# A change to a kernel

A Trainium2 kernel in Tile for eight cores. Each change is traced through the code before it is run; then its result is given, and at the end why.

## The inputs

From the reference program:

~~~python
kernel_name = 'mk_macaron_d1_jaxref_r8_a52be8'
_drawn_inputs = setup_float32
def setup_float32(seed: int=0):
    np.random.seed(seed)
    _w = jnp.asarray
    def _L0_attn_setup():
        import jax, jax.numpy as jnp
        import numpy as np
        E = 256
        H = 3
        key = jax.random.key(0)
        ks = jax.random.split(key, 6)
        B, N = (4, 256)
        x = jax.random.normal(ks[0], (B, N, E), dtype=jnp.float32)
        Wq = jax.random.normal(ks[1], (H, E, E), dtype=jnp.float32) * 0.02
        Wk = jax.random.normal(ks[2], (H, E, E), dtype=jnp.float32) * 0.02
        Wv = jax.random.normal(ks[3], (H, E, E), dtype=jnp.float32) * 0.02
        fc_w = jax.random.normal(ks[4], (E, E), dtype=jnp.float32) * 0.02
        fc_b = jax.random.normal(ks[5], (E,), dtype=jnp.float32) * 0.02
        return {'x': x, 'Wq': Wq, 'Wk': Wk, 'Wv': Wv, 'fc_w': fc_w, 'fc_b': fc_b}
    _L0_attn_in = _L0_attn_setup()
    def _L0_ffn_setup():
        import jax, jax.numpy as jnp
        import numpy as np
        B, S, H = (1, 128, 256)
        F = 128
        E = 16
        K = 2
        NS = 1
        ROUTE_SCALE = 1.0
        key = jax.random.key(0)
        ks = jax.random.split(key, 8)
        def w(k, shape, fan_in):
            return jax.random.normal(k, shape, jnp.float32) * fan_in ** (-0.5)
        return {'hidden_states': jax.random.normal(ks[0], (B, S, H), jnp.float32), 'gate_w': w(ks[1], (H, E), H), 'expert_bias': jnp.zeros((E,), jnp.float32), 'shared_gate_w': w(ks[2], (H, F * NS), H), 'shared_up_w': w(ks[3], (H, F * NS), H), 'shared_down_w': w(ks[4], (F * NS, H), F * NS), 'experts_gate_up': w(ks[5], (E, H, 2 * F), H), 'experts_down': w(ks[6], (E, F, H), F)}
    _L0_ffn_in = _L0_ffn_setup()
    _d = {'L0_attn_x': _L0_attn_in['x'], 'L0_attn_Wq': _L0_attn_in['Wq'], 'L0_attn_Wk': _L0_attn_in['Wk'], 'L0_attn_Wv': _L0_attn_in['Wv'], 'L0_attn_fc_w': _L0_attn_in['fc_w'], 'L0_attn_fc_b': _L0_attn_in['fc_b'], 'L0_ffn_gate_w': _L0_ffn_in['gate_w'], 'L0_ffn_expert_bias': _L0_ffn_in['expert_bias'], 'L0_ffn_shared_gate_w': _L0_ffn_in['shared_gate_w'], 'L0_ffn_shared_up_w': _L0_ffn_in['shared_up_w'], 'L0_ffn_shared_down_w': _L0_ffn_in['shared_down_w'], 'L0_ffn_experts_gate_up': _L0_ffn_in['experts_gate_up'], 'L0_ffn_experts_down': _L0_ffn_in['experts_down']}
    _x0 = _d['L0_attn_x']
    _d['L0_attn_x'] = jax.random.normal(jax.random.fold_in(jax.random.key(0), 1), (4, 512, 256), dtype=_x0.dtype)
    del _x0
    return _d
def setup_float32(seed=0):
    import zlib
    import numpy as np
    out = dict(_drawn_inputs(seed))
    spreads = {'L0_ffn_expert_bias': (0.0, 0.1)}
    factors = {'L0_attn_Wq': 8.0,
     'L0_attn_Wk': 8.0,
     'L0_attn_Wv': 6.719,
     'L0_attn_fc_w': 7.094,
     'L0_attn_fc_b': 4.942}
    for name, (base, spread) in spreads.items():
        noise = np.random.default_rng([zlib.crc32(name.encode()), seed]).standard_normal(out[name].shape)
        drawn = base * np.exp(spread * noise) if base else spread * noise
        out[name] = jnp.asarray(drawn.astype(out[name].dtype))
    for name, factor in factors.items():
        out[name] = (out[name] * factor).astype(out[name].dtype)
    return out
def setup_inputs():
    return {k: jnp.asarray(v).astype(jnp.bfloat16) for k, v in setup_float32(0).items()}
~~~

## The kernel

This version passes the check below.

~~~python
import concourse.bass as bass
import concourse.tile as tile
from concourse import mybir
from concourse.masks import make_identity
from concourse.libnrt import PhysicalAddress, logical_to_physical_core_id, get_dma_mask_from_physical
BF = mybir.dt.bfloat16
F32 = mybir.dt.float32
I32 = mybir.dt.int32
AF = mybir.ActivationFunctionType
ALU = mybir.AluOpType
AX = mybir.AxisListType
POOL = mybir.EngineType.Pool
SP = mybir.EngineType.SP
NE = 16
NH = 3
LN_SET = "natural_log_exp_and_others"
SILU_SET = "silu_and_others"
EXP_SET = "exp_and_others"
PR = {
    "cb1": [103.2, 67.0], "B": [143.2], "u1": [-3.5, 99.1], "wg": [4.8], "dn": [1.6], "ln2": [155.1, 81.3], "M": [168.4, 220.1], "Z": [5.3, 12.2],
    "Ze": [82.1, 90.7], "S": [11.2, 70.2], "mx": [79.8, 155.7], "ex": [41.7, 164.2], "rc": [-15.2, 183.0], "V": [142.8, 145.0], "vv": [164.0, 210.3],
    "AV": [128.4, 142.1], "ev": [94.0, -3.0], "AVo": [214.9, 182.1], "x2": [-53.1, 245.2], "ln3": [21.7, 143.7], "rt2": [41.7, -28.6],
    "n1": [2, 6], "n2": [4, 0], "xt": [130.0, 7.0],
    "cb2": [151.3, 156.4], "u2": [144.2, 161.9],
}
LANES = (0x001F, 0x03E0, 0xFC00)
def input_shard_spec():
    return {
        "L0_attn_x": ("core_a", ("core_b", "hbm"), None),
        "L0_attn_Wk": (None, None, "core_b"),
        "L0_attn_Wq": (None, None, "hbm"),
        "L0_attn_Wv": (None, None, "core_b"),
        "L0_attn_fc_w": ("hbm", None),
    }
class Ps:
    def __init__(self, n=1):
        self.n, self.users, self.banks = n, [], None
        self.left, self.last = 0, 0.0
class Op:
    pass
class Scheduler:
    LAT = {"pe": 0.2, "act": 0.16, "dve": 0.14, "pool": 0.1}
    def __init__(self, nbanks):
        self.ops, self.nbanks = [], nbanks
    def op(self, eng, fn, deps=(), prio=0, alloc=(), ps=(), at=0.0):
        o = Op()
        o.alts, o.fn, o.prio, o.at = eng, fn, prio, at
        o.deps = [d if isinstance(d, tuple) else (d, 0.0) for d in deps if d is not None]
        o.alloc = list(alloc)
        o.start = None
        o.idx = len(self.ops)
        o.need = sum(p.n for p in o.alloc)
        o.psums = list(alloc) + list(ps)
        for p in o.psums:
            p.users.append(o)
            p.left += 1
        self.ops.append(o)
        return o
    def after(self, o, dep):
        o.deps.append((dep, 0.0))
    def solve(self):
        for o in self.ops:
            o.wait = len(o.deps)
            o.outs = []
            o.at_eng = {}
        for o in self.ops:
            for d, x in o.deps:
                d.outs.append((o, x))
        live = [o for o in self.ops if o.wait == 0]
        free = {}
        bank = [(0.0, None)] * self.nbanks
        done = 0
        while done < len(self.ops):
            ts = []
            for t, p in bank:
                if p is None:
                    ts.append(t)
                elif p.left == 0:
                    ts.append(p.last + 0.2)
            ts.sort()
            cand, blocked = [], []
            for o in live:
                need = o.need
                best = None
                for eng, cost in o.alts:
                    s = max(o.at_eng.get(eng, o.at), free.get(eng, 0.0))
                    if need:
                        if len(ts) < need:
                            blocked.append((o.prio, s))
                            continue
                        if ts[need - 1] > s:
                            blocked.append((o.prio, s))
                            s = ts[need - 1]
                    if best is None or s + cost < best[0] + best[2] - 1e-9:
                        best = (s, eng, cost)
                if best:
                    cand.append((best[0], o.prio, o.idx, o, best[1], best[2]))
            ok = [c for c in cand if not c[3].need or not any(p < c[1] and r <= c[0] for p, r in blocked)] or cand
            assert ok, "no instruction can be placed"
            t0 = min(c[0] for c in ok)
            first = min((c for c in ok if c[0] <= t0 + 1e-9), key=lambda c: (c[1], c[2]))
            s, _, _, o, eng, cost = min((c for c in ok if c[4] == first[4] and c[0] <= t0 + (0.2 if c[1] < 10 else 0.05)), key=lambda c: (c[1], c[2]))
            if eng == "pe" and s < 5.0:
                cost *= 1.6
            o.start, o.end, o.eng = s, s + cost, eng
            free[eng] = s + cost
            for p in o.alloc:
                p.banks = []
                for i in sorted(range(self.nbanks), key=lambda i: bank[i][0] if bank[i][1] is None else (bank[i][1].last + 0.2 if bank[i][1].left == 0 else 1e9)):
                    if len(p.banks) < p.n:
                        p.banks.append(i)
                        bank[i] = (s, p)
            for p in o.psums:
                p.left -= 1
                p.last = max(p.last, o.end)
            live.remove(o)
            done += 1
            for u, x in o.outs:
                u.wait -= 1
                for e, _ in u.alts:
                    u.at_eng[e] = max(u.at_eng.get(e, u.at), o.end + x + (0.0 if eng == e == "pe" else self.LAT[eng]))
                if u.wait == 0:
                    live.append(u)
        self.ops.sort(key=lambda o: (o.start, o.idx))
        return self.ops
    def fill(self, eng, cost, fn, margin):
        held = [[] for _ in range(self.nbanks)]
        for o in self.ops:
            for p in o.alloc:
                for b in p.banks:
                    held[b].append((o.start - 0.3, max(u.end for u in p.users) + 0.3))
        mine = [o for o in self.ops if o.eng == eng]
        for a, b in zip(mine, mine[1:]):
            n = int((b.start - a.end - margin) / cost)
            free = [k for k in range(self.nbanks) if all(e <= a.end or s >= b.start for s, e in held[k])]
            for i in range(n if free else 0):
                o = Op()
                o.alts, o.prio, o.deps, o.alloc, o.idx, o.eng = [], 999, [], [], a.idx, eng
                o.start = a.end + i * cost
                o.end = o.start + cost
                o.fn = lambda g, k=free[-1]: fn(g, k)
                self.ops.append(o)
        self.ops.sort(key=lambda o: (o.start, o.idx))
def kernel(tc, ins, outs):
    nc = tc.nc
    out = outs[0]
    with (
        tc.sbuf_pool(name="sb", bufs=1) as sb,
        tc.psum_pool(name="pp", bufs=1) as pp,
        tc.manual_schedule(),
    ):
        n_tiles = [0]
        def T(shape, dt=BF, name="t"):
            n_tiles[0] += 1
            return sb.tile(shape, dt, name=f"{name}{n_tiles[0]}")
        banks = [pp.tile([128, 512], F32, name=f"b{i}") for i in range(8)]
        S = Scheduler(8)
        EN = {"pe": nc.tensor, "act": nc.scalar, "dve": nc.vector, "pool": nc.gpsimd}
        def view(p, i=0, dt=F32):
            ap = banks[p.banks[i]][:]
            return ap if dt == F32 else ap.bitcast(dt)
        arr = {}
        clock = [0.97, 0.6]
        def load(dst, src, key, kb):
            nc.sync.dma_start(out=dst, in_=src)
            clock[1] += 0.379
            clock[0] = max(clock[0], clock[1]) + kb / 330.0
            arr[key] = clock[0] + 0.95
        xs = T([128, 2, 256])
        gw = T([128, 2, NE])
        wq, wk, wv = (T([128, NH, 2, 128]) for _ in range(3))
        fcw = T([128, 256])
        gu_w = T([128, NE, 2, 256])
        dn_w = T([128, NE, 256])
        sg_w, su_w = T([128, 2, 128]), T([128, 2, 128])
        sd_w = T([128, 256])
        bias_bf = T([128, NE])
        fcb_bf = T([128, 256])
        for t in range(2):
            load(xs[:, t], ins["L0_attn_x"][t], ("x", t), 60)
        nc.scalar.preload_act_table_set(LN_SET)
        def load_gu(e, n):
            load(gu_w[:, e : e + n], ins["L0_ffn_experts_gate_up"][e : e + n].rearrange("e (p k) f -> p e k f", p=128), None, 131 * n)
            for q in range(n):
                arr["gu", e + q] = arr[None]
        def load_dn(e, n):
            load(dn_w[:, e : e + n], ins["L0_ffn_experts_down"][e : e + n].rearrange("e p f -> p e f"), None, 65.5 * n)
            for q in range(n):
                arr["dn", e + q] = arr[None]
        load_gu(0, 2)
        load(sg_w[:], ins["L0_ffn_shared_gate_w"][:, :].rearrange("(p k) f -> p k f", k=2), "sg", 65.5)
        load(gw[:], ins["L0_ffn_gate_w"][:, :].rearrange("(p k) e -> p k e", k=2), "gw", 37)
        load(su_w[:], ins["L0_ffn_shared_up_w"][:, :].rearrange("(p k) f -> p k f", k=2), "su", 65.5)
        load_gu(2, 2)
        load(bias_bf[:], ins["L0_ffn_expert_bias"][:].rearrange("(o e) -> o e", o=1).broadcast_to([128, NE]), "bias", 19)
        load_gu(4, 2)
        load(sd_w[:], ins["L0_ffn_shared_down_w"][:, :], "sd", 65.5)
        load_gu(6, 2)
        load_dn(0, 4)
        load_gu(8, 2)
        load_gu(10, 2)
        load_dn(4, 4)
        load_gu(12, 2)
        load_gu(14, 2)
        load_dn(8, 4)
        load_dn(12, 4)
        for name, w in (("wk", wk), ("wq", wq)):
            load(w[:], ins["L0_attn_W" + name[1]][:, :, :].rearrange("h (p k) e -> p h k e", k=2), name, 196)
        load(fcw[:], ins["L0_attn_fc_w"][:, :], "fcw", 65.5)
        load(wv[:], ins["L0_attn_Wv"][:, :, :].rearrange("h (p k) e -> p h k e", k=2), "wv", 196)
        load(fcb_bf[:], ins["L0_attn_fc_b"][:].rearrange("(o e) -> o e", o=1).broadcast_to([128, 256]), "fcb", 64)
        ident = T([128, 128], name="ident")
        eps = T([128, 1], F32)
        ones = T([128, 128])
        warm = T([128, 256])
        nc.vector.memset(warm[:], 0.0)
        make_identity(nc, ident[:])
        nc.gpsimd.memset(eps[:], 1e-5)
        nc.gpsimd.memset(ones[:], 1.0)
        gwh = T([128, 2, NE])
        c4 = T([128, 2, 2, 4, 32])
        tie = T([128, NE], F32)
        bias2 = T([128, 2, NE], F32)
        nc.gpsimd.memset(c4[:], 0.0)
        for e in range(NE):
            nc.gpsimd.memset(tie[:, e : e + 1], -e * 2.0**-22)
        o_gwh = S.op([("pool", 0.25)], lambda g: g.tensor_scalar(gwh[:], gw[:], 0.5, None, op0=ALU.mult), prio=0, at=arr["gw"] + 0.1)
        o_bias = [S.op([("pool", 0.17)], lambda g, t=t: g.tensor_tensor(bias2[:, t], tie[:], bias_bf[:], op=ALU.add), prio=1, at=arr["bias"] + 0.1) for t in range(2)]
        xg = [T([128, 4, 2, 128], name="xg") for t in range(2)]
        rcv = [T([128, 4, 256], name="rcv") for t in range(2)]
        mT = T([128, 2, 2, NH * 128], name="mT")
        bT = T([128, 2, 2, NH * 128], name="bT")
        gath = [T([128, 8, 256], name="gath") for t in range(2)]
        def dve(cost, fn, deps, prio, ps=(), at=0.0):
            return S.op([("dve", cost)], fn, deps, prio, ps=ps, at=at)
        def pol(fn, deps, prio, cost=0.12):
            return S.op([("pool", cost)], fn, deps, prio)
        def act(cost, fn, deps, prio, ps=(), at=0.0):
            return S.op([("act", cost)], fn, deps, prio, ps=ps, at=at)
        def pe(cols, fn, deps, prio, alloc=(), ps=(), at=0.0):
            return S.op([("pe", cols / 1950.0)], fn, deps, prio, alloc=alloc, ps=ps, at=at)
        def evac(dst, src, n, deps, prio, p, mul=None, engs="ad", bf=False):
            extra = 0.09 if mul is not None and not isinstance(mul, float) else 0.0
            alts = []
            if "a" in engs:
                alts.append(("act", 0.055 + n * 0.00083 + extra))
            if "d" in engs:
                alts.append(("dve", (0.065 + n * 0.00052) if bf and mul is None else 0.065 + n * 0.00104 + extra * 0.7))
            def fn(g):
                if g is nc.scalar:
                    g.copy(dst, src()) if mul is None else g.mul(dst, src(), mul)
                else:
                    g.tensor_copy(dst, src()) if mul is None else g.tensor_scalar(dst, src(), mul, None, op0=ALU.mult)
            return S.op(alts, fn, deps, prio, ps=[p])
        def tpose(srcs, dst, deps, prio, engs="ad", at=0.0):
            p = Ps()
            n = len(srcs)
            def fn(g):
                for i, s in enumerate(srcs):
                    g.transpose(view(p, 0, BF)[:, 128 * i : 128 * i + 128], s, ident[:])
            o = pe(128 * n, fn, deps, prio, alloc=[p], at=at)
            return evac(dst, lambda: view(p, 0, BF)[:, 0 : 128 * n].rearrange("p (k n) -> p k n", n=128), 128 * n, [o], prio, p, engs=engs, bf=True)
        def halves(ap):
            return [ap[:, 0:128], ap[:, 128:256]]
        def evenodd(ap):
            v = ap.rearrange("p (n k) -> p k n", k=2)
            return [v[:, 0], v[:, 1]]
        def newton(mv, y, deps, prio):
            ve, nv, tt = T([128, 1], F32), T([128, 1], F32), T([128, 1], F32)
            a = S.op([("dve", 0.07), ("pool", 0.18)], lambda g: g.tensor_scalar(ve[:], mv[:, 1:2], 1e-5, None, op0=ALU.add), deps, prio)
            b = S.op([("dve", 0.07), ("pool", 0.15)], lambda g: g.tensor_scalar(y[:].bitcast(I32), ve[:].bitcast(I32), -0.5, 1597463007.0, op0=ALU.mult, op1=ALU.add), [a], prio)
            c = S.op([("dve", 0.07), ("pool", 0.18)], lambda g: g.tensor_scalar(nv[:], ve[:], -0.5, None, op0=ALU.mult), [a], prio)
            for _ in range(2):
                t = S.op([("dve", 0.19), ("pool", 0.315)], lambda g: g.tensor_scalar(tt[:], y[:], y[:], nv[:], op0=ALU.mult, op1=ALU.mult), [b, c], prio)
                b = S.op([("dve", 0.13), ("pool", 0.235)], lambda g: g.tensor_scalar(y[:], tt[:], 1.5, y[:], op0=ALU.add, op1=ALU.mult), [t], prio)
            return b
        def ln_act(mv, y, deps, prio):
            lv = T([128, 1], F32)
            a = act(0.19, lambda g: g.activation(lv[:], mv[:, 1:2], AF.Ln, bias=eps[:]), deps, prio)
            return act(0.1, lambda g: g.activation(y[:], lv[:], AF.Exp, scale=-0.5), [a], prio)
        def layernorm(src, dst, deps, prio, table=None, split=halves):
            st, mv, y, xn = T([128, 6], F32), T([128, 2], F32), T([128, 1], F32), T([128, 256])
            a = dve(0.335, lambda g: g.bn_stats(st[:], src), deps, prio)
            b = dve(0.075, lambda g: g.bn_aggr(mv[:], st[:]), [a], prio)
            r = ln_act(mv, y, [b, table], prio) if table else newton(mv, y, [b], prio)
            x = dve(0.325, lambda g: g.tensor_scalar(xn[:], src, mv[:, 0:1], y[:], op0=ALU.subtract, op1=ALU.mult), [r], prio)
            return tpose(split(xn[:]), dst, [x], prio), r
        def select(th, sgn, f, ts, deps, prio):
            sc, sel, w = (T([128, 2, NE], F32) for _ in range(3))
            m8, den, rec = T([128, 2, 8], F32), T([128, 2], F32), T([128, 2], F32)
            sl = slice(ts[0], ts[-1] + 1)
            a = dve(0.08, lambda g: g.tensor_scalar(sc[:, sl], th[:, sl], 0.5 * sgn, 0.5, op0=ALU.mult, op1=ALU.add), deps, prio)
            b = dve(0.1, lambda g: g.tensor_tensor(sel[:, sl], sc[:, sl], bias2[:, sl], op=ALU.add), [a] + o_bias, prio)
            m = [dve(0.085, lambda g, t=t: g.max(m8[:, t], sel[:, t]), [b], prio) for t in ts]
            ws = [
                dve(
                    0.15,
                    lambda g, t=t: g.scalar_tensor_tensor(w[:, t], sel[:, t], m8[:, t, 1:2], sc[:, t], op0=ALU.is_ge, op1=ALU.mult, accum_out=den[:, t : t + 1]),
                    [m[i]],
                    prio,
                )
                for i, t in enumerate(ts)
            ]
            d = dve(0.07, lambda g: g.tensor_scalar(den[:, sl], den[:, sl], 1e-20, None, op0=ALU.add), ws, prio)
            r = dve(0.075, lambda g: g.reciprocal(rec[:, sl], den[:, sl]), [d], prio)
            return [
                dve(
                    0.163,
                    lambda g, t=t: g.tensor_scalar(c4[:, f, t, :, 0:NE], w[:, t].unsqueeze(1).to_broadcast([128, 4, NE]), rec[:, t : t + 1], None, op0=ALU.mult),
                    [r],
                    prio,
                )
                for t in ts
            ]
        def broadcast_comb(f, t, cB, deps, prio, direct=0, width=4):
            cT = T([128, 1, 128])
            o = tpose([c4[:, f, t].rearrange("p a b -> p (a b)")], cT[:], deps, prio)
            res = []
            for half in range(4 // width):
                p = Ps(width)
                def fn(g, p=p, half=half):
                    for r in range(4):
                        for q in range(width):
                            i = width * half + q
                            g.matmul(
                                view(p, q)[:, 128 * r : 128 * r + 128],
                                ident[32 * i : 32 * i + 16, 36 * i + r : 36 * i + r + 1].to_broadcast([16, 128]),
                                cT[32 * i : 32 * i + 16, 0],
                                start=True,
                                stop=True,
                            )
                m = pe(730, fn, [o], prio + 0.01 * half, alloc=[p])
                for q in range(width):
                    i = width * half + q
                    if half < direct:
                        res.append((m, p, q))
                    else:
                        res.append(evac(cB[:, 4 * i : 4 * i + 4, t], lambda q=q, p=p: view(p, q).rearrange("p (r n) -> p r n", r=4), 512, [m], prio + 0.002 * i, p))
            return res
        class Unit:
            pass
        def gate_up(kind, e, t, xT_, deps, prio, table, by_tanh):
            u = Unit()
            u.kind, u.e, u.t = kind, e, t
            p = Ps()
            n = u.n = 128 if kind == "s" else 256
            def fn(g):
                ps = view(p).rearrange("p (a n) -> p a n", a=2)
                for half in range(2):
                    if kind == "p":
                        for q in range(2):
                            for k in range(2):
                                g.matmul(ps[:, half, 128 * q : 128 * q + 128], gu_w[:, e + q, k, 128 * half : 128 * half + 128], xT_[:, k], start=k == 0, stop=k == 1)
                    else:
                        for k in range(2):
                            lhs = (su_w if half else sg_w)[:, k] if e < 0 else gu_w[:, e, k, 128 * half : 128 * half + 128]
                            g.matmul(ps[:, half, 0:n], lhs, xT_[:, k], start=k == 0, stop=k == 1)
            at = arr["su"] if e < 0 else arr["gu", e + 1 if kind == "p" else e]
            o = pe(4 * n, fn, deps, prio, alloc=[p], at=at)
            s, u.g = None if by_tanh else T([128, n]), T([128, n])
            c = 0.065 + n * 0.00106
            if by_tanh:
                th, s2 = T([128, n], F32), T([128, n], F32)
                o = act(0.055 + n * 0.00083, lambda g: g.activation(th[:], view(p)[:, 0:n], AF.Tanh, scale=0.5), [o, table], prio, ps=[p])
                o = dve(c, lambda g: g.scalar_tensor_tensor(s2[:], th[:], 1.0, view(p)[:, 0:n], op0=ALU.add, op1=ALU.mult), [o], prio, ps=[p])
                u.og = dve(c, lambda g: g.scalar_tensor_tensor(u.g[:], s2[:], 0.5, view(p)[:, 256 : 256 + n], op0=ALU.mult, op1=ALU.mult), [o], prio, ps=[p])
            else:
                o = act(0.055 + n * 0.00083, lambda g: g.activation(s[:], view(p)[:, 0:n], AF.Silu), [o, table], prio, ps=[p])
                u.og = dve(c, lambda g: g.tensor_tensor(u.g[:], s[:], view(p)[:, 256 : 256 + n], op=ALU.mult), [o], prio, ps=[p])
            u.oa = o
            u.by_tanh = by_tanh
            u.h, u.oh, u.prio = u.g, u.og, prio
            return u
        def weigh(u, cB, src):
            u.h = T([128, 256])
            b = src[u.e // 4]
            if isinstance(b, tuple):
                m, p, i = b
                c = 128 * (u.e % 4)
                u.oh = dve(0.336, lambda g: g.tensor_tensor(u.h[:], u.g[:], view(p, i)[:, c : c + 256], op=ALU.mult), [u.og, m], u.prio + PR["wg"][0], ps=[p])
            else:
                u.oh = S.op(
                    [("dve", 0.205), ("pool", 0.63)],
                    lambda g: g.tensor_tensor(u.h[:].rearrange("p (a b) -> p a b", a=2), u.g[:].rearrange("p (a b) -> p a b", a=2), cB[:, u.e : u.e + 2, u.t], op=ALU.mult),
                    [u.og, b],
                    u.prio + PR["wg"][0],
                )
        def down(u, t, acc, prev, first, last, alloc):
            def fn(g):
                a = view(acc)[:, 0:256]
                if u.kind == "p":
                    for q in range(2):
                        g.matmul(a, u.h[:, 128 * q : 128 * q + 128], dn_w[:, u.e + q], start=first and q == 0, stop=last and q == 1)
                else:
                    q = t if u.kind == "c" else 0
                    g.matmul(a, u.h[:, 128 * q : 128 * q + 128], sd_w[:] if u.e < 0 else dn_w[:, u.e], start=first, stop=last)
            at = arr["sd"] if u.e < 0 else arr["dn", u.e + 1 if u.kind == "p" else u.e]
            return pe(512 if u.kind == "p" else 256, fn, [u.oh, prev], u.prio + PR["dn"][0], alloc=[acc] if alloc else [], ps=[] if alloc else [acc], at=at)
        def chain_down(units, t, acc):
            prev = None
            units = units[1:3] + units[:1] + units[3:]
            for i, u in enumerate(units):
                prev = down(u, t, acc, prev, i == 0, i == len(units) - 1, i == 0)
            return prev
        with tc.collective(
            replica_groups=[list(range(8))],
            shared_outs=[xg[0][:], xg[1][:], rcv[0][:], rcv[1][:], gath[0][:], gath[1][:], mT[:], bT[:]],
            sems=9,
        ) as cc:
            def send_group(dst, srcs, s):
                for arm in tc.SwitchCoreId([POOL], n=256):
                    par = arm.node_id_4 & 1
                    lg = arm.logical % 128
                    ts = []
                    for j in range(1, 4):
                        ph = PhysicalAddress.from_phys(logical_to_physical_core_id(lg ^ j, par, trn_type="TRN2"))
                        ts.append(bass.RemoteDMATransfer(dma_engine_mask=LANES[j - 1], src=srcs[j - 1], dst=bass.Dst(dst[:, j], rid=ph.rid, pnc=ph.pnc, write_sem=cc.sems[s].sem)))
                    cc.remote_dma_fused(ts, local_sem=cc.sems[8])
                cc.wait_inc(cc.sems[s], 16, acquire=[dst[:, 1:4]])
            def send_block(dst, src, s):
                for arm in tc.SwitchCoreId([POOL], n=256):
                    par = arm.node_id_4 & 1
                    lg = arm.logical % 128
                    q = lg % 4
                    to = [PhysicalAddress.from_phys(logical_to_physical_core_id(lg ^ j, par, trn_type="TRN2")) for j in range(4)]
                    d = dst[:, q // 2, q % 2]
                    cc.remote_dma_fused(
                        [bass.RemoteDMATransfer(dma_engine_mask=0xFFFF, src=src, dsts=[bass.Dst(d, rid=ph.rid, pnc=ph.pnc, write_sem=cc.sems[s].sem) for ph in to])],
                        local_sem=cc.sems[8],
                    )
                cc.wait_inc(cc.sems[s], 64, acquire=[dst[:]])
            def send_root(g, src, s, last):
                for arm in tc.SwitchCoreId([POOL], n=256):
                    par = arm.node_id_4 & 1
                    lg = arm.logical % 128
                    r = lg % 8
                    root = PhysicalAddress.from_phys(logical_to_physical_core_id(lg - r, par, trn_type="TRN2"))
                    mask = lambda ph: get_dma_mask_from_physical(ph % 128, root.phys % 128)
                    if r:
                        cc.remote_dma(g[:, r], src, remote_sem=cc.sems[s], pid=root.pnc, routing_id=root.rid, dma_engine_mask=mask(arm.pa.phys), local_sem=cc.sems[8])
                    else:
                        tot = sum(bin(mask(logical_to_physical_core_id(lg + j, par, trn_type="TRN2"))).count("1") for j in range(1, 8))
                        cc.wait_inc(cc.sems[s], tot, acquire=[g[:, 1:8]])
                    if last:
                        own = bin(mask(arm.pa.phys)).count("1") if r else 0
                        cc.wait_inc(cc.sems[8], 6 * 16 + 2 * own, block_collective=True)
            pw = Ps()
            for i in range(8):
                pe(262, lambda g: g.matmul(view(pw)[:, 0:256], warm[:, 0:128], warm[:], start=True, stop=True), [], -10, alloc=[] if i else [pw], ps=[pw] if i else [], at=0.2)
            for i in range(5):
                pe(256, lambda g: g.matmul(view(pw)[:, 0:256], warm[:, 0:128], warm[:], start=True, stop=True), [], 60, ps=[pw], at=2.7)
            xT = T([128, 2, 256])
            o_xT = []
            for t in range(2):
                p = Ps()
                o_xT.append(None)
                def fn(g, t=t, p=p):
                    for k in range(2):
                        g.transpose(view(p, 0, BF)[:, 128 * k : 128 * k + 128], evenodd(xs[:, t])[k], ident[:])
                o = pe(256, fn, [], 0, alloc=[p], at=arr["x", t])
                o_xT[t] = evac(xT[:, :, 128 * t : 128 * t + 128], lambda p=p: view(p, 0, BF)[:, 0:256].rearrange("p (k n) -> p k n", n=128), 256, [o], 0, p, engs="d" if t else "a", bf=True)
            st1, mv1, lv1, rs1 = T([128, 2, 6], F32), T([128, 2, 2], F32), T([128, 2], F32), T([128, 2], F32)
            ag = []
            for t in range(2):
                a = dve(0.335, lambda g, t=t: g.bn_stats(st1[:, t], xs[:, t]), [], -1, at=arr["x", t])
                ag.append(dve(0.075, lambda g, t=t: g.bn_aggr(mv1[:, t], st1[:, t]), [a], -1))
            o_rs = []
            for t in range(2):
                a = act(0.19, lambda g, t=t: g.activation(lv1[:, t : t + 1], mv1[:, t, 1:2], AF.Ln, bias=eps[:]), [ag[t]], -1)
                o_rs.append(act(0.1, lambda g, t=t: g.activation(rs1[:, t : t + 1], lv1[:, t : t + 1], AF.Exp, scale=-0.5), [a], -1))
            o_silu1 = act(1.283, lambda g: g.preload_act_table_set(SILU_SET), o_rs, -1)
            xnT1 = T([128, 2, 256])
            o_xn = []
            for t in range(2):
                xn = T([128, 256])
                a = dve(0.256, lambda g, t=t, xn=xn: g.tensor_scalar(xn[:], xs[:, t], mv1[:, t, 0:1], rs1[:, t : t + 1], op0=ALU.subtract, op1=ALU.mult), [o_rs[t]], -1)
                o_xn.append(tpose(evenodd(xn[:]), xnT1[:, :, 128 * t : 128 * t + 128], [a], -1, engs="d"))
            pl = Ps()
            def fn(g):
                lg = view(pl)[:, 0:48].rearrange("p (a e) -> p a e", a=3)
                for k in range(2):
                    g.matmul(lg[:, 2], ones[:], gwh[:, k], start=k == 0, stop=k == 1)
                for t in range(2):
                    for k in range(2):
                        g.matmul(lg[:, t], xT[:, k, 128 * t : 128 * t + 128], gwh[:, k], start=k == 0, stop=k == 1)
            o = pe(150, fn, o_xT + [o_gwh], 0, alloc=[pl])
            cs, nl, th1 = T([128, NE], F32), T([128, 2, NE], F32), T([128, 2, NE], F32)
            a = dve(0.08, lambda g: g.tensor_copy(cs[:], view(pl)[:, 32:48]), [o], 0, ps=[pl])
            o_th = []
            for t in range(2):
                b = dve(0.146, lambda g, t=t: g.scalar_tensor_tensor(nl[:, t], cs[:], mv1[:, t, 0:1], view(pl)[:, 16 * t : 16 * t + 16], op0=ALU.mult, op1=ALU.subtract), [a, ag[t]], 0, ps=[pl])
                o_th.append(act(0.2, lambda g, t=t: g.activation(th1[:, t], nl[:, t], AF.Tanh, scale=rs1[:, t : t + 1]), [b, o_silu1], 0))
            cB1 = T([128, NE, 2, 128], name="cB")
            o_c4 = select(th1, -1.0, 0, [0, 1], o_th, 0)
            o_cB1 = [broadcast_comb(0, t, cB1, [o_c4[t]], PR["cb1"][t], width=2 if t else 4) for t in range(2)]
            def weight_product(dst, wa, rhs, scale, deps, prio, at, sem):
                part = T([128, NH * 128])
                p = Ps()
                def fn(g):
                    for h in range(NH):
                        for k in range(2):
                            g.matmul(view(p)[:, 128 * h : 128 * h + 128], wa[:, h, k], rhs(k, h), start=k == 0, stop=k == 1)
                o = pe(768, fn, deps, prio, alloc=[p], at=at)
                o = evac(part[:], lambda: view(p)[:, 0:384], 384, [o], prio, p, mul=scale)
                return (S.op([("pool", 0.5)], lambda g: send_block(dst, part[:], sem), [o], prio), 2.3)
            o_bT = weight_product(bT, wk, lambda k, h: wq[:, h, k], 1.0 / 16, [], PR["B"][0], arr["wq"], 7)
            us = [[], []]
            KINDS = [("s", -1)] + [("p", e) for e in range(0, NE, 2)]
            o_exp = act(1.283, lambda g: g.preload_act_table_set(EXP_SET), [], PR["xt"][0])
            for t in range(2):
                for i, (kind, e) in enumerate(KINDS):
                    late = i >= len(KINDS) - PR["n1"][t]
                    u = gate_up(kind, e, t, xnT1[:, :, 128 * t : 128 * t + 128], [o_xn[t]], PR["u1"][t] + 2 * i, o_exp if late else o_silu1, late)
                    if e >= 0:
                        weigh(u, cB1, o_cB1[t])
                    if not late:
                        S.after(o_exp, u.oa)
                    us[t].append(u)
            for o in o_th:
                S.after(o_exp, o)
            x1, x1b, x2 = (T([128, 2, 256], F32) for _ in range(3))
            acc1 = [Ps(), Ps()]
            o_a1 = [chain_down(us[t], t, acc1[t]) for t in range(2)]
            o_own, o_xg, o_x1b = [], [], []
            for t in range(2):
                a = dve(0.335, lambda g, t=t: g.scalar_tensor_tensor(x1[:, t], view(acc1[t])[:, 0:256], 0.5, xs[:, t], op0=ALU.mult, op1=ALU.add), [o_a1[t]], PR["ln2"][t], ps=[acc1[t]])
                o, _ = layernorm(x1[:, t], xg[t][:, 0], [a], PR["ln2"][t])
                o_own.append(o)
                s = S.op([("pool", 0.5)], lambda g, t=t: send_group(xg[t], [xg[t][:, 0]] * 3, t), [o], 5 + t)
                o_xg.append((s, 2.1))
                o_x1b.append(S.op([("pool", 0.63)], lambda g, t=t: g.tensor_tensor(x1b[:, t], x1[:, t], fcb_bf[:], op=ALU.add), [a], 180 + t, at=arr["fcb"]))
            fcT = T([128, 2, 128])
            o = tpose(evenodd(fcw[:]), fcT[:], [], PR["M"][0], at=arr["fcw"])
            o_mT = weight_product(mT, wv, lambda k, h: fcT[:, k], 1.0 / 3, [o], PR["M"][1], arr["wv"], 6)
            zT = T([128, 2, NH, 2, 128], name="zT")
            eT = T([128, 2, NH, 4, 128], name="eT")
            vv = T([128, 2, NH, 256], name="vv")
            pe_sb = T([128, 2, 3, 256], name="pe")
            o_e = []
            o_rcv = []
            O = []
            o_x2 = []
            for t in range(2):
                o_z = []
                for h in range(NH):
                    p = Ps()
                    def fn(g, h=h, t=t, p=p):
                        for et in range(2):
                            for k in range(2):
                                g.matmul(view(p)[:, 128 * et : 128 * et + 128], bT[:, k, et, 128 * h : 128 * h + 128], xg[t][:, 0, k], start=k == 0, stop=k == 1)
                    o = pe(512, fn, [o_own[t], o_bT], PR["Z"][t], alloc=[p])
                    o_z.append(evac(zT[:, t, h].rearrange("p a b -> p (a b)"), lambda p=p: view(p)[:, 0:256], 256, [o], PR["Ze"][t], p))
                o_rc = []
                o_et = []
                for h in range(NH):
                    p = Ps()
                    nm, sm, rc = T([128, 1], F32), T([128, 1], F32), T([128, 1], F32)
                    def fn(g, h=h, t=t, p=p):
                        for k in range(2):
                            g.matmul(view(p).rearrange("p (a b) -> p a b", a=4), zT[:, t, h, k], xg[t][:, :, k, :], start=k == 0, stop=k == 1)
                    o = pe(1024, fn, [o_z[h], o_xg[t]], PR["S"][t], alloc=[p])
                    o = dve(0.6, lambda g, p=p, nm=nm: g.tensor_reduce(nm[:], view(p), axis=AX.X, op=ALU.max, negate=True), [o], PR["mx"][t], ps=[p])
                    o = act(0.67, lambda g, p=p, nm=nm, sm=sm, h=h, t=t: g.activation(eT[:, t, h].rearrange("p a b -> p (a b)"), view(p), AF.Exp, bias=nm[:], accum_out=sm[:]), [o, o_exp], PR["ex"][t], ps=[p])
                    o_et.append(o)
                    o_e.append(o)
                    rcp = dve(0.075, lambda g, rc=rc, sm=sm: g.reciprocal(rc[:], sm[:]), [o], PR["rc"][t])
                    o_rc.append((rcp, rc))
                o_v = []
                pv = [Ps(), Ps()]
                for h in range(NH):
                    p, c = (pv[0], 256 * h) if h < 2 else (pv[1], 0)
                    def fn(g, h=h, t=t, p=p, c=c):
                        for k in range(2):
                            g.matmul(view(p)[:, c : c + 256].rearrange("p (a b) -> p a b", a=2), xg[t][:, 0, k], mT[:, k, :, 128 * h : 128 * h + 128], start=k == 0, stop=k == 1)
                    o = pe(512, fn, [o_own[t], o_mT], PR["V"][t], alloc=[] if h == 1 else [p], ps=[p] if h == 1 else [])
                    o_v.append(evac(vv[:, t, h], lambda p=p, c=c: view(p)[:, c : c + 256], 256, [o, o_rc[h][0]], PR["vv"][t], p, mul=o_rc[h][1][:]))
                pP, pO = [Ps(), Ps(), Ps()], Ps()
                O.append(pO)
                for h in range(NH):
                    def fn(g, h=h, t=t, pP=pP):
                        for j in range(1, 4):
                            g.matmul(view(pP[j - 1])[:, 0:256], eT[:, t, h, j], vv[:, t, h], start=h == 0, stop=h == NH - 1)
                    o = pe(768, fn, [o_v[h], o_et[h]], PR["AV"][t], alloc=[] if h else pP, ps=pP if h else [])
                    def fn(g, h=h, t=t, pO=pO):
                        g.matmul(view(pO)[:, 0:256], eT[:, t, h, 0], vv[:, t, h], start=h == 0, stop=t == 1 and h == NH - 1)
                    o_own_av = pe(256, fn, [o_v[h], o_et[h]], PR["AVo"][t], alloc=[] if h else [pO], ps=[pO] if h else [])
                ev = [evac(pe_sb[:, t, j], lambda p=pP[j]: view(p)[:, 0:256], 256, [o], PR["ev"][t], pP[j]) for j in range(3)]
                s = S.op([("pool", 0.5)], lambda g, t=t: send_group(rcv[t], [pe_sb[:, t, j] for j in range(3)], 2 + t), ev, 5 + t)
                def fn(g, t=t, pO=pO):
                    for j in range(1, 4):
                        g.matmul(view(pO)[:, 0:256], ident[:], rcv[t][:, j], start=False, stop=j == 3)
                if t:
                    r2 = T([128, 256], F32)
                    o = dve(0.3, lambda g, r2=r2: g.tensor_tensor(r2[:], rcv[1][:, 1], rcv[1][:, 2], op=ALU.add), [(s, 2.1)], PR["x2"][t])
                    o = dve(0.3, lambda g, r2=r2: g.tensor_tensor(r2[:], r2[:], rcv[1][:, 3], op=ALU.add), [o], PR["x2"][t])
                    o = S.op([("pool", 0.63)], lambda g, r2=r2: g.tensor_tensor(x1b[:, 1], x1b[:, 1], r2[:], op=ALU.add), [o, o_x1b[1]], PR["x2"][t])
                    o = (o, 0.0), (o_own_av, 0.0)
                else:
                    o = ((pe(768, fn, [o_own_av, (s, 2.1)], PR["x2"][t], ps=[pO]), 0.0),)
                o_x2.append(dve(0.335, lambda g, t=t, pO=pO: g.tensor_tensor(x2[:, t], view(pO)[:, 0:256], x1b[:, t], op=ALU.add), [*o, o_x1b[t]], PR["x2"][t], ps=[pO]))
            cB2 = T([128, NE, 2, 128], name="cB")
            fin = T([128, 2, 256])
            ov = out[:, :, :].rearrange("(a t) (q p) d -> p a q t d", p=128, t=2)
            def store(t):
                g = gath[t][:].rearrange("p (a q) d -> p a q d", a=2)
                for arm in tc.SwitchCoreId([SP], n=256):
                    if arm.logical % 8 == 0:
                        nc.sync.dma_start(out=ov[:, 0, 0, t], in_=fin[:, t])
                        nc.sync.dma_start(out=ov[:, 0, 1:4, t], in_=g[:, 0, 1:4])
                        nc.sync.dma_start(out=ov[:, 1, :, t], in_=g[:, 1])
            o_silu2 = act(1.283, lambda g: g.preload_act_table_set(SILU_SET), o_e, PR["xt"][1])
            for t in range(2):
                xnT3 = T([128, 2, 128])
                o_xn3, _ = layernorm(x2[:, t], xnT3[:], [o_x2[t]], PR["ln3"][t], None, evenodd)
                p = Ps()
                def fn(g, xnT3=xnT3, p=p):
                    for k in range(2):
                        g.matmul(view(p)[:, 0:16], xnT3[:, k], gw[:, k], start=k == 0, stop=k == 1)
                o = pe(60, fn, [o_xn3], PR["rt2"][t], alloc=[p])
                th = T([128, 2, NE], F32)
                o = act(0.08, lambda g, th=th, p=p, t=t: g.activation(th[:, t], view(p)[:, 0:16], AF.Tanh, scale=0.5), [o, o_exp], PR["rt2"][t], ps=[p])
                o_c = select(th, 1.0, 1, [t], [o], PR["rt2"][t])
                o_cB = broadcast_comb(1, t, cB2, o_c, PR["cb2"][t])
                us = []
                for i, (kind, e) in enumerate(KINDS):
                    early = i < PR["n2"][t]
                    u = gate_up(kind, e, t, xnT3, [o_xn3], PR["u2"][t] + 2 * i, o_exp if early else o_silu2, early)
                    if e >= 0:
                        weigh(u, cB2, o_cB)
                    us.append(u)
                acc = Ps()
                o = chain_down(us, t, acc)
                o = dve(0.335, lambda g, t=t, acc=acc: g.scalar_tensor_tensor(fin[:, t], view(acc)[:, 0:256], 0.5, x2[:, t], op0=ALU.mult, op1=ALU.add), [o], 9, ps=[acc])
                def fn(g, t=t):
                    send_root(gath[t], fin[:, t], 4 + t, t == 1)
                    store(t)
                S.op([("pool", 0.5)], fn, [o], 9)
            S.solve()
            S.fill("pe", 0.135, lambda g, k: g.matmul(banks[k][:, 0:256], warm[:, 0:128], warm[:], start=True, stop=True), 0.2)
            for o in S.ops:
                o.fn(EN[o.eng])
~~~

## The check

Each version is built for the chip and then run in the instruction-level simulator with its race detector on. The run must end, and the outputs must be finite and agree with the reference within bounds. A version can fail by a data race, a semaphore race, a deadlock, NaN or inf, wrong values, a read of memory that it has not written, or a refusal by the build. The simulator fills memory that was never written with NaN and refuses most reads of bytes that still belong to an earlier tile. Tile gives a tile its slot at its first write; tiles of one tag take their slots in the order in which the code first writes them, while other ready work may be reordered; a deadlock over slots is found when the kernel is built.

## Change 1, to the kernel above

~~~diff
--- before.py
+++ after.py
@@ -266,14 +266,7 @@
             v = ap.rearrange("p (n k) -> p k n", k=2)
             return [v[:, 0], v[:, 1]]
         def newton(mv, y, deps, prio):
-            ve, nv, tt = T([128, 1], F32), T([128, 1], F32), T([128, 1], F32)
-            a = S.op([("dve", 0.07), ("pool", 0.18)], lambda g: g.tensor_scalar(ve[:], mv[:, 1:2], 1e-5, None, op0=ALU.add), deps, prio)
-            b = S.op([("dve", 0.07), ("pool", 0.15)], lambda g: g.tensor_scalar(y[:].bitcast(I32), ve[:].bitcast(I32), -0.5, 1597463007.0, op0=ALU.mult, op1=ALU.add), [a], prio)
-            c = S.op([("dve", 0.07), ("pool", 0.18)], lambda g: g.tensor_scalar(nv[:], ve[:], -0.5, None, op0=ALU.mult), [a], prio)
-            for _ in range(2):
-                t = S.op([("dve", 0.19), ("pool", 0.315)], lambda g: g.tensor_scalar(tt[:], y[:], y[:], nv[:], op0=ALU.mult, op1=ALU.mult), [b, c], prio)
-                b = S.op([("dve", 0.13), ("pool", 0.235)], lambda g: g.tensor_scalar(y[:], tt[:], 1.5, y[:], op0=ALU.add, op1=ALU.mult), [t], prio)
-            return b
+            return S.op([("dve", 0.08), ("pool", 0.3)], lambda g: g.tensor_scalar(y[:], mv[:, 1:2], 1e-5, -0.5, op0=ALU.add, op1=ALU.pow), deps, prio)
         def ln_act(mv, y, deps, prio):
             lv = T([128, 1], F32)
             a = act(0.19, lambda g: g.activation(lv[:], mv[:, 1:2], AF.Ln, bias=eps[:]), deps, prio)
~~~

### Trace

1. The diff has one hunk, inside `newton(mv, y, deps, prio)`. It removes the tiles `ve`, `nv`, `tt` and seven scheduled instructions (add eps, bit-trick seed, half-negation, two Newton rounds of two). It puts in one `tensor_scalar(y[:], mv[:, 1:2], 1e-5, -0.5, op0=ALU.add, op1=ALU.pow)` with alternatives `("dve", 0.08), ("pool", 0.3)`. Buffers touched: `mv` [128,2] F32 read, `y` [128,1] F32 written. No PSUM bank, semaphore, DMA or tag is named.

2. Callers. `layernorm` calls `newton(mv, y, [b], prio)` when `table` is falsy. The two uses are `layernorm(x1[:, t], xg[t][:, 0], [a], PR["ln2"][t])` and `layernorm(x2[:, t], xnT3[:], [o_x2[t]], PR["ln3"][t], None, evenodd)`, each for t = 0 and 1. That gives four calls. The first layer's `rs1` comes from Ln and Exp on the scalar engine and is untouched.

3. Values. y = (var + 1e-5)^(-0.5) is exactly the rstd that the removed rounds approximated. The order is op0 with the first scalar, then op1 with the second: (var + 1e-5) pow -0.5, base to the exponent, matching the operand order seen in `tensor_scalar(xn[:], src, mv[:, 0:1], y[:], op0=ALU.subtract, op1=ALU.mult)`, where src minus mean is meant. Could the base be negative or zero? Column 1 of `bn_aggr` is a variance, at least 0 up to rounding, and 1e-5 is added; x1 and x2 rows hold normal data of order one. The base stays near 1, so no NaN arises.

4. Is the operand form legal on both candidate engines? Input and output are SBUF, F32, [128,1], start partition 0, both scalars immediates. GpSimd cannot reach PSUM, but neither operand is there. The offset of `mv[:, 1:2]` is 4 bytes, a multiple of the element size.

5. Is `pow` itself executable on whichever engine the solver picks? The ALU operation is a two-operand op like the others in `AluOpType`. The Trainium skill does not say whether pow is in the Vector ALU or the Pool software; it names transcendentals as not VectorE's work, which covers exp and sqrt in its engine table. If the builder refuses pow on Pool, the choice of engine matters, so the solver is followed next.

6. Engine choice in `solve`: for each alternative, `s = max(o.at_eng.get(eng, o.at), free.get(eng, 0.0))`, and the alternative with the smallest `s + cost` wins. The dependency `b` is `bn_aggr` on dve. Both engines receive o.end + 0.14 since `e == "pe"` is false. With both idle, dve ends 0.22 earlier. Pool wins only where dve is booked more than 0.22 beyond it. In the middle of the kernel dve carries weighing and evacuation in pieces of 0.2 to 0.6, so a Pool choice at one of four calls is possible. The placement cannot be computed here by hand; the old form gave Pool similar openings with mult and add.

7. Ordering. The returned Op replaces `b`, and `x` depends on `[r]`, so `xn` is computed after y is written. `r` is also returned, but callers discard it as `_`. Under `tc.manual_schedule()` the emission order is `S.ops` sorted by start, and y's only writer is solved before its reader. mv is written by `bn_aggr`, dependency `[b]`. If the op lands on Pool, the RAW between dve and pool crosses engines; Tile tracks it from the tile accesses. No stale read is left.

8. Side effects on the schedule. The solver is rerun with shorter chains, so bank assignments and PE fills shift. Can shifted timing break PSUM? Bank choice requires `p.left == 0`, and fills use a bank free across the gap; banks are Tile tiles, so program order gives dependencies. `view` is called at emission, after banks are set. The sends keep priorities 5 + t and 9; relative order of Pool sends can move, yet each has its own semaphore index 0 to 7, and the final `wait_inc(cc.sems[8], 6 * 16 + 2 * own...)` sits with the t = 1 root send. Would t = 1 precede t = 0 there? n2 and priorities already let t = 0's chain begin well ahead: its x2 lies ahead by priority -53.1 against 245.2. The removed time falls on the chains of both t alike, so the order likely stands.

9. Space: three [128,1] F32 tiles per call disappear, four calls, so the sum falls. No name `ve`, `nv` or `tt` is used elsewhere.

10. Weighing. Data flow, shapes and values hold. The riskiest access is `op1=ALU.pow` on an engine that the printed lines leave to the solver; a builder refusal is the leading way to fail, and wrong values come far behind. The read of `mv[:, 1:2]` is closed by `[b]` in `newton(mv, y, [b], prio)`. The forecast is a pass, with the refusal of pow as the residual risk.

Verdict before the run: it passes the check (chance of passing: 71 in 100).

### Result

The version was refused by the build.

~~~text
AssertionError: tensor_scalar on nc.gpsimd: op0=add and op1=pow must each be one of bypass, add, subtract, mult, max, min, is_equal, is_gt, is_ge, is_le, is_lt, the Pool engine's TENSOR_SCALAR op set (neuron-cc: NCC_IXCG966 "Instruction engine check failed (Pool)"; a bit-vector op pair is a Vector-engine-only form there, NCC_IBIR766). not_equal and the bit-vector ops run on nc.vector.tensor_scalar; divide, pow, mod and abs_max on neither engine's tensor_scalar
~~~

## Why change 1 failed

Another version passed the same check. Against the failing version:

~~~diff
--- before.py
+++ after.py
@@ -266,7 +266,24 @@
             v = ap.rearrange("p (n k) -> p k n", k=2)
             return [v[:, 0], v[:, 1]]
         def newton(mv, y, deps, prio):
-            return S.op([("dve", 0.08), ("pool", 0.3)], lambda g: g.tensor_scalar(y[:], mv[:, 1:2], 1e-5, -0.5, op0=ALU.add, op1=ALU.pow), deps, prio)
+            ve, nv, tt = T([128, 1], F32), T([128, 1], F32), T([128, 1], F32)
+            a = S.op([("dve", 0.07), ("pool", 0.18)], lambda g: g.tensor_scalar(ve[:], mv[:, 1:2], 1e-5, None, op0=ALU.add), deps, prio)
+            b = S.op([("dve", 0.07), ("pool", 0.15)], lambda g: g.tensor_scalar(y[:].bitcast(I32), ve[:].bitcast(I32), -0.5, 1597463007.0, op0=ALU.mult, op1=ALU.add), [a], prio)
+            c = S.op([("dve", 0.07), ("pool", 0.18)], lambda g: g.tensor_scalar(nv[:], ve[:], -0.5, None, op0=ALU.mult), [a], prio)
+            def cube(g):
+                if g is nc.vector:
+                    g.scalar_tensor_tensor(tt[:], y[:], nv[:], y[:], op0=ALU.mult, op1=ALU.mult)
+                else:
+                    g.tensor_scalar(tt[:], y[:], y[:], nv[:], op0=ALU.mult, op1=ALU.mult)
+            def step(g):
+                if g is nc.vector:
+                    g.scalar_tensor_tensor(y[:], tt[:], 1.5, y[:], op0=ALU.add, op1=ALU.mult)
+                else:
+                    g.tensor_scalar(y[:], tt[:], 1.5, y[:], op0=ALU.add, op1=ALU.mult)
+            for _ in range(2):
+                t = S.op([("dve", 0.13), ("pool", 0.315)], cube, [b, c], prio)
+                b = S.op([("dve", 0.07), ("pool", 0.235)], step, [t], prio)
+            return b
         def ln_act(mv, y, deps, prio):
             lv = T([128, 1], F32)
             a = act(0.19, lambda g: g.activation(lv[:], mv[:, 1:2], AF.Ln, bias=eps[:]), deps, prio)
~~~

The refusal comes from the single line that change 1 puts into `newton`: `g.tensor_scalar(y[:], mv[:, 1:2], 1e-5, -0.5, op0=ALU.add, op1=ALU.pow)`, offered to `[("dve", 0.08), ("pool", 0.3)]`. The scheduler gave at least one of the four calls to Pool: the message names `tensor_scalar on nc.gpsimd`. When that call was emitted by `o.fn(EN[o.eng])`, the builder compared both operations with Pool's TENSOR_SCALAR set; `add` is in it, `pow` is not, and the assertion stopped the build.

The deciding rule comes from the message. It also says that `divide, pow, mod and abs_max` run on neither engine's `tensor_scalar`, so by that text a Vector placement would not have been accepted either. Which of the four calls met the assertion is not printed.

The repair removes the `pow` line and restores the bit-trick seed with two rounds built from `mult` and `add`, both in the listed set. That cures the fault. The `cube` and `step` functions, which use `scalar_tensor_tensor` on Vector, alter how the rounds are issued there and are not needed to remove `pow`.

On a chip. The build refuses this version, so no program exists and nothing reaches a chip.

The trace in hindsight. Step 5 had the right suspicion and did not settle it. It said "The ALU operation is a two-operand op like the others in `AluOpType`"; step 10 kept a refusal of `pow` as the leading risk, yet forecast a pass. Being a member of the enumeration was taken as support by the instruction.

The printed code gave a warning: every `tensor_scalar` offered to Pool there uses only `mult` and `add`, and `newton` spent a seed and two rounds on what one `pow` would have given. That is a hint, not proof; the rule itself is in the message.

Step 5 made the engine choice matter and step 6 followed it, though the message bars `pow` in `tensor_scalar` on both engines. Step 4 asked whether the operand form is legal on both engines; it checked memory, dtype, shape, start partition, scalars and offset, and not the operations.

Step 8 said that each send "has its own semaphore index 0 to 7", which matches the code. Its sentence "The sends keep priorities 5 + t and 9" is false for two of the eight: `weight_product` issues `send_block` at `PR["B"][0]` and `PR["M"][1]`, which are 143.2 and 220.1. Its claim that the send order stands was argued from priorities and was not put to a run. Neither point bears on the refusal.

To carry over. When a change puts a new ALU operation into a `tensor_scalar`, check that operation against the set accepted for every engine in the alternatives list; membership in `AluOpType` does not settle it.
